# A change to a kernel

A Trainium2 kernel in raw Bass. Each change is traced through the code before it is run; then its result is given, and at the end why.

## The inputs

From the reference program:

~~~python
kernel_name = 'mk_vit_tower_d1_tok_img1024_r4_7af507'
~~~

The reference program's inputs, by name, type and shape:

~~~text
x: float32 [32, 3, 96, 96]
L0_tok_W: float32 [256, 768]
L0_tok_b: float32 [256]
L0_attn_Wq: float32 [256, 256]
L0_attn_bq: float32 [256]
L0_attn_Wk: float32 [256, 256]
L0_attn_bk: float32 [256]
L0_attn_Wv: float32 [256, 256]
L0_attn_bv: float32 [256]
L0_attn_Wo: float32 [256, 256]
L0_attn_bo: float32 [256]
L0_ffn_W_r: float32 [256, 256]
L0_ffn_W_k: float32 [256, 256]
L0_ffn_W_v: float32 [256, 256]
L0_ffn_mu_r: float32 [256]
L0_ffn_mu_k: float32 [256]
~~~

## The kernel

This version passes the check below.

~~~python
from contextlib import ExitStack
import concourse.bass as bass
from concourse import mybir
BATCH, CHANNELS, IMAGE, PATCH = 32, 3, 96, 16
GRID = IMAGE // PATCH
SEQ = GRID * GRID
TOKENS = BATCH * SEQ
PIXELS = CHANNELS * PATCH * PATCH
P = 128
DIM, HEADS = 256, 16
HEAD_DIM = DIM // HEADS
FC = DIM // P
PC = PIXELS // P
TILES = TOKENS // P
LN_EPS = 1e-5
MASKED = -1e38
GB = 8
GROUP = GB * SEQ
GROUPS = TOKENS // GROUP
HALF = P // 2
ROWS = HALF + SEQ
PAIRS = BATCH // 2
GP = GB // 2
QUAD = HALF // HEAD_DIM
HEAD_PAIRS = HEADS // 2
MIX_TILES = 3
MIX = MIX_TILES * P
MIXES = TILES // MIX_TILES
CONSTS = P + SEQ + QUAD
PIX_RAW = 4
W_TOK_PARTS = 3
HI, LO = 0, 1
PASSES = ((HI, LO), (LO, HI), (HI, HI))
INPUTS = ["patches", "w_tok", "w_k", "w_q", "w_v", "w_o", "w_fk", "w_r", "w_fv",
          "b_tok", "b_o", "columns", "consts"]
WK, WQ, WV, WO, WFK, WR, WFV = range(7)
W_ORDER = (WV, WK, WQ, WO, WFK, WR, WFV)
START = 10
STEPS = START + PAIRS + 12
SCHEDULE = [([], []) for _ in range(STEPS)]
def plan(step, place, *pieces):
    SCHEDULE[step][place].extend(pieces)
for g in range(GROUPS):
    at = 6 if g == 0 else START + GP * (g - 1)
    plan(at, 0, ("v", g, 0))
    plan(at, 1, ("v", g, 1))
    for c in range(FC):
        plan(at + 1 + c, 0, ("k", g, c))
        plan(at + 1 + c, 1, ("q", g, c))
    for n in range(GP):
        plan(at + (2, 3, 3, 4)[n], n % 2, ("vt", GP * g + n))
for t in range(TILES):
    at = START + 3 + -(-(t + 1) * P // (2 * SEQ))
    plan(at, 1, ("o", t))
    plan(at + 1, 0, ("norm", t))
    plan(at + 1, 1, ("t2", t))
for u, at in enumerate((START + 11, START + 16, START + 21)):
    plan(at, 0, ("mix", u, 0))
    plan(at + 1, 0, ("mix", u, 1))
    plan(at + 2, 0, ("fk", u, 0), ("r", MIX_TILES * u))
    plan(at + 2, 1, ("fk", u, 1), ("r", MIX_TILES * u + 1))
    plan(at + 3, 0, ("r", MIX_TILES * u + 2), ("fv", MIX_TILES * u))
    plan(at + 3, 1, ("fv", MIX_TILES * u + 1), ("fv", MIX_TILES * u + 2))
def vit_tower(nc, patches, w_tok, w_k, w_q, w_v, w_o, w_fk, w_r, w_fv,
              b_tok, b_o, columns, consts, out):
    f32, f32r, bf16 = mybir.dt.float32, mybir.dt.float32r, mybir.dt.bfloat16
    ALU, ACT, AX = mybir.AluOpType, mybir.ActivationFunctionType, mybir.AxisListType
    ctx = ExitStack()
    with ctx:
        def sb(name, shape, dt=f32, scope=ctx):
            return scope.enter_context(nc.sbuf_tensor(name, shape, dt))
        def sem(name):
            return ctx.enter_context(nc.semaphore(name))
        w = sb("w", [P, 7, 2, FC, DIM], f32r)
        tok_bias, o_bias = sb("tok_bias", [P, DIM]), sb("o_bias", [P, DIM])
        cols = sb("cols", [P, 5, FC])
        bq, bk, bv, mu = cols[:, 0, :], cols[:, 1, :], cols[:, 2, :], cols[:, 3:5, :]
        one_less_mu = sb("one_less_mu", [P, 2, FC])
        const = sb("const", [P, CONSTS])
        ident = const[:, 0:P]
        causal = const[:, P:P + SEQ]
        head_mask = const[:, P + SEQ:CONSTS]
        ident_bf = sb("ident_bf", [P, P], bf16)
        causal_bf = sb("causal_bf", [P, GB, SEQ], bf16)
        power = sb("power", [P, 1])
        h = sb("h", [P, TILES, DIM])
        stats = sb("stats", [P, 2, TILES, 6])
        moments = sb("moments", [P, 2, TILES, 2])
        var_eps = sb("var_eps", [P, 2, TILES])
        rstd = sb("rstd", [P, 2, TILES])
        normed = sb("normed", [P, 2, DIM])
        y1 = sb("y1", [P, 2, FC, TOKENS], f32r)
        y2 = sb("y2", [P, FC, TOKENS])
        attn = sb("attn", [P, 2, FC, TOKENS], f32r)
        qT = sb("qT", [P, 2, FC, 2, GROUP])
        k_raw = sb("k_raw", [P, FC, GROUP])
        km = sb("km", [P, 2, FC, QUAD, GROUP])
        vT = sb("vT", [P, FC, GB, 2, HALF])
        vb = sb("vb", [P, 2, GB, HEAD_PAIRS, 2 * HEAD_DIM])
        with ExitStack() as early:
            w_raw = sb("w_raw", [P, 7, FC, DIM], scope=early)
        diff = sb("diff", [P, 2, HEADS, SEQ])
        probs = sb("probs", [P, 3, HEADS, HALF])
        row_max = sb("row_max", [P, 2, HEADS])
        row_sum = sb("row_sum", [P, 2, HEADS])
        row_inv = sb("row_inv", [P, 2, HEADS])
        pT = sb("pT", [P, 2, HEAD_PAIRS, 2, SEQ])
        with ExitStack() as early:
            tok_w_raw = sb("tok_w_raw", [P, PC, DIM], scope=early)
            tok_w = sb("tok_w", [P, 2, PC, DIM], f32r, scope=early)
            pix_raw = sb("pix_raw", [P, PIX_RAW, PC, P], scope=early)
            pix = sb("pix", [P, 2, 2, PC, P], f32r, scope=early)
        mix_sum = sb("mix_sum", [P, 2, MIX])
        mixed = sb("mixed", [P, 2, 2, 2, FC, MIX], f32r)
        relu = sb("relu", [P, FC, MIX])
        square = sb("square", [P, FC, MIX])
        keys_sq = sb("keys_sq", [P, 2, FC, MIX], f32r)
        gate = sb("gate", [P, MIX_TILES, DIM])
        final = sb("final", [P, 2, DIM])
        bank = [ctx.enter_context(nc.psum_tensor(f"bank{i}", [P, 512], f32)) for i in range(8)]
        dma_pix = [sem(f"dma_pix{t}") for t in range(TILES)]
        dma_w = [sem(f"dma_w{n}") for n in range(7)]
        dma_wtok = [sem(f"dma_wtok{n}") for n in range(W_TOK_PARTS)]
        dma_const, dma_bias, dma_o_bias, dma_cols = sem("dma_const"), sem("dma_bias"), sem("dma_o_bias"), sem("dma_cols")
        probs_zeroed, bf_ready, less_ready, zeroed = (sem("probs_zeroed"), sem("bf_ready"), sem("less_ready"),
                                                      sem("zeroed"))
        wtok_hi, wtok_lo, w_hi, w_lo = sem("wtok_hi"), sem("wtok_lo"), sem("w_hi"), sem("w_lo")
        pix_hi, pix_lo, embedded, h_ready = sem("pix_hi"), sem("pix_lo"), sem("embedded"), sem("h_ready")
        bn_done, stats_ready, eps_added, rstd_ready = sem("bn_done"), sem("stats_ready"), sem("eps_added"), sem("rstd_ready")
        normed_ready, norm_transposed = sem("normed_ready"), sem("norm_transposed")
        y1_hi, y1_lo, y2_ready, resid_ready = sem("y1_hi"), sem("y1_lo"), sem("y2_ready"), sem("resid_ready")
        q_done, k_done, v_done, vt_done = sem("q_done"), sem("k_done"), sem("v_done"), sem("vt_done")
        q_ready, k_raw_ready, k_ready, k_last_ready = sem("q_ready"), sem("k_raw_ready"), sem("k_ready"), sem("k_last_ready")
        vT_ready, v_even_ready, v_odd_ready = sem("vT_ready"), sem("v_even_ready"), sem("v_odd_ready")
        scored, max_ready, diff_ready = sem("scored"), sem("max_ready"), sem("diff_ready")
        exp_ready, sum_ready, inv_ready, probs_ready = sem("exp_ready"), sem("sum_ready"), sem("inv_ready"), sem("probs_ready")
        probs_transposed, pT_ready = sem("probs_transposed"), sem("pT_ready")
        attended, attn_hi, attn_lo, projected = sem("attended"), sem("attn_hi"), sem("attn_lo"), sem("projected")
        scaled, mix_ready, mixed_hi, mixed_lo = sem("scaled"), sem("mix_ready"), sem("mixed_hi"), sem("mixed_lo")
        fk_done, relu_ready, square_ready, keys_hi, keys_lo = (sem("fk_done"), sem("relu_ready"), sem("square_ready"),
                                                               sem("keys_hi"), sem("keys_lo"))
        r_done, gate_ready, fv_done, gated, final_ready = (sem("r_done"), sem("gate_ready"), sem("fv_done"),
                                                           sem("gated"), sem("final_ready"))
        stored = [sem("stored_even"), sem("stored_odd")]
        S_BANKS, T_BANKS, O_BANK = (0, 1, 2), (4, 5), 3
        def dense_bank(kind, *a):
            if kind in ("k", "v"):
                return 6 + (a[1] if kind == "v" else 0)
            if kind == "q":
                return 7
            if kind == "vt":
                return 6 + a[0] % 2
            if kind == "o":
                return 6
            if kind == "t2":
                return 7
            if kind == "fk":
                return 6 + a[1] if a[0] < MIXES - 1 else 4 + a[1]
            if kind == "r":
                return 6 + a[0] % 2 if a[0] < 2 * MIX_TILES else a[0] % 3
            return 6 + a[0] % 2
        def pair_place(p):
            half, chunk, m = p // 4, (p // 2) % 2, p % 2
            return chunk, (half * 2 + m) * 32, chunk * 4 + half * 2 + m
        def value_heads(n, odd):
            b = bank[dense_bank("vt", n)][odd * HALF:(odd + 1) * HALF, :]
            return b.rearrange("p (b h o d) -> p b h o d", b=2, o=2, d=HEAD_DIM)[:, :, :, odd]
        def value_slots(n, odd):
            rows = vb[odd * HALF:(odd + 1) * HALF, (n // GP) % 2, 2 * (n % GP):2 * (n % GP) + 2]
            return rows[:, :, :, odd * HEAD_DIM:(odd + 1) * HEAD_DIM]
        block = ctx.enter_context(nc.Block())
        @block.sync
        def _(sp):
            def load_pixels(t):
                if t >= PIX_RAW:
                    sp.wait_ge(pix_lo, t - PIX_RAW + 1)
                sp.dma_start(pix_raw[:, t % PIX_RAW], patches[t]).then_inc(dma_pix[t], 16)
            def load_weight(n):
                sp.dma_start(w_raw[:, n], (w_k, w_q, w_v, w_o, w_fk, w_r, w_fv)[n]).then_inc(dma_w[n], 16)
            part = PC // W_TOK_PARTS
            for n in range(W_TOK_PARTS):
                sp.dma_start(tok_w_raw[:, n * part:(n + 1) * part], w_tok[:, n * part:(n + 1) * part]
                             ).then_inc(dma_wtok[n], 16)
                if n == 0:
                    load_pixels(0)
            for t in range(1, PIX_RAW):
                load_pixels(t)
                if t == 1:
                    sp.dma_start(tok_bias[:], b_tok.to_broadcast([P, DIM])).then_inc(dma_bias, 16)
                    sp.dma_start(const[:], consts).then_inc(dma_const, 16)
                load_weight((None, WV, WK, WQ)[t])
            sp.dma_start(cols[:], columns).then_inc(dma_cols, 16)
            for t in range(PIX_RAW, TILES):
                load_pixels(t)
                if t - PIX_RAW < 4:
                    load_weight(WO + t - PIX_RAW)
            sp.dma_start(o_bias[:], b_o.to_broadcast([P, DIM])).then_inc(dma_o_bias, 16)
            for t in range(TILES):
                sp.wait_ge(final_ready, t + 1)
                sp.dma_start(out[t * P:(t + 1) * P, :], final[:, t % 2]).then_inc(stored[t % 2], 16)
            sp.wait_ge(stored[0], 16 * (TILES - TILES // 2))
            sp.wait_ge(stored[1], 16 * (TILES // 2))
        @block.scalar
        def _(act):
            def weight_hi(n):
                n = W_ORDER[n]
                act.wait_ge(dma_w[n], 16)
                nc.scalar.activation(w[:, n, HI], w_raw[:, n], ACT.Copy).then_inc(w_hi, 1)
            def pixels_hi(t):
                act.wait_ge(dma_pix[t], 16)
                if t >= 2:
                    act.wait_ge(embedded, t - 1)
                nc.scalar.activation(pix[:, t % 2, HI], pix_raw[:, t % PIX_RAW], ACT.Copy).then_inc(pix_hi, 1)
            def y1_high(t):
                act.wait_ge(norm_transposed, t + 1)
                nc.scalar.activation(y1[:, HI, :, t * P:(t + 1) * P],
                                     bank[T_BANKS[t % 2]][:, 0:DIM].rearrange("p (c n) -> p c n", c=FC),
                                     ACT.Copy).then_inc(y1_hi, 1)
            def exponentials(i):
                act.wait_ge(diff_ready, 2 * i + 2)
                if i == 0:
                    act.wait_ge(probs_zeroed, 1)
                if i >= 3:
                    act.wait_ge(probs_transposed, 2 * (i - 2))
                nc.scalar.activation(probs[:, i % 3, :, 0:SEQ], diff[:, i % 2], ACT.Exp,
                                     scale=HEAD_DIM ** -0.5).then_inc(exp_ready, 1)
            def probs_out(i):
                for part in range(2):
                    act.wait_ge(probs_transposed, 2 * i + part + 1)
                    if i >= 2:
                        act.wait_ge(attended, i - 1)
                    nc.scalar.activation(pT[:, i % 2, 4 * part:4 * part + 4],
                                         bank[T_BANKS[part]][:, :].rearrange("p (h b q) -> p h b q", h=4, b=2)
                                         [:, :, :, 0:SEQ], ACT.Copy).then_inc(pT_ready, 1)
            def attention_high(i):
                act.wait_ge(attended, i + 1)
                nc.scalar.activation(attn[:, HI, :, i * 2 * SEQ:(i + 1) * 2 * SEQ],
                                     bank[O_BANK][:, 0:FC * 2 * SEQ].rearrange("p (c n) -> p c n", c=FC),
                                     ACT.Copy).then_inc(attn_hi, 1)
            def piece(kind, *a):
                if kind == "k":
                    g, c = a
                    act.wait_ge(k_done, FC * g + c + 1)
                    if g:
                        act.wait_ge(k_ready, FC * (g - 1) + c + 1)
                        act.wait_ge(k_last_ready, FC * (g - 1) + c + 1)
                    nc.scalar.activation(k_raw[:, c], bank[dense_bank("k", g, c)][:, 0:GROUP], ACT.Identity,
                                         bias=bk[:, c:c + 1]).then_inc(k_raw_ready, 1)
                if kind == "q":
                    g, c = a
                    act.wait_ge(q_done, FC * g + c + 1)
                    if g >= 2:
                        act.wait_ge(scored, 2 * GP * (g - 1))
                    for half in range(2):
                        rows = slice(half * HALF, (half + 1) * HALF)
                        last = nc.scalar.activation(qT[rows, g % 2, c, half], bank[dense_bank("q", g, c)][rows, 0:GROUP],
                                                    ACT.Identity, bias=bq[rows, c:c + 1])
                    last.then_inc(q_ready, 1)
                if kind == "v":
                    g, c = a
                    act.wait_ge(v_done, FC * g + c + 1)
                    if g:
                        act.wait_ge(vt_done, GP * g)
                    nc.scalar.activation(vT[:, c, :, :, 0:SEQ],
                                         bank[dense_bank("v", g, c)][:, 0:GROUP].rearrange("p (b k) -> p b k", b=GB)
                                         .unsqueeze(2).to_broadcast([P, GB, 2, SEQ]),
                                         ACT.Identity, bias=bv[:, c:c + 1]).then_inc(vT_ready, 1)
                if kind == "vt":
                    n, = a
                    act.wait_ge(vt_done, n + 1)
                    if n >= 2 * GP:
                        act.wait_ge(attended, n - 2 * GP + 1)
                    nc.scalar.activation(value_slots(n, 1), value_heads(n, 1), ACT.Copy).then_inc(v_odd_ready, 1)
                if kind == "t2":
                    t, = a
                    act.wait_ge(norm_transposed, TILES + t + 1)
                    nc.scalar.activation(y2[:, :, t * P:(t + 1) * P],
                                         bank[dense_bank("t2", t)][:, 0:DIM].rearrange("p (c n) -> p c n", c=FC),
                                         ACT.Copy).then_inc(y2_ready, 1)
                if kind == "mix":
                    u, which = a
                    for c in range(FC + 1):
                        n = 4 * u + FC * which + c
                        if c < FC:
                            act.wait_ge(y2_ready, MIX_TILES * (u + 1))
                            if n >= 2:
                                act.wait_ge(mixed_lo, n - 1)
                            nc.scalar.activation(mix_sum[:, n % 2], y2[:, c, u * MIX:(u + 1) * MIX], ACT.Copy,
                                                 scale=mu[:, which, c:c + 1]).then_inc(scaled, 1)
                        if c:
                            act.wait_ge(mix_ready, n)
                            if u >= 2:
                                act.wait_ge(*((fk_done, FC * (u - 1)), (r_done, MIX_TILES * (u - 1)))[which])
                            nc.scalar.activation(mixed[:, u % 2, which, HI, c - 1], mix_sum[:, (n - 1) % 2],
                                                 ACT.Copy).then_inc(mixed_hi, 1)
                if kind == "fk":
                    u, c = a
                    n = FC * u + c
                    act.wait_ge(fk_done, n + 1)
                    if u:
                        act.wait_ge(square_ready, n - FC + 1)
                        act.wait_ge(fv_done, MIX_TILES * u)
                    nc.scalar.activation(relu[:, c], bank[dense_bank("fk", u, c)][:, 0:MIX], ACT.Relu
                                         ).then_inc(relu_ready, 1)
                    act.wait_ge(relu_ready, n + 1)
                    nc.scalar.activation(keys_sq[:, HI, c], relu[:, c], ACT.Square).then_inc(keys_hi, 1)
                if kind == "r":
                    t, = a
                    act.wait_ge(r_done, t + 1)
                    if t >= MIX_TILES:
                        act.wait_ge(gated, t - MIX_TILES + 1)
                    nc.scalar.activation(gate[:, t % MIX_TILES], bank[dense_bank("r", t)][:, 0:DIM], ACT.Tanh,
                                         scale=0.5).then_inc(gate_ready, 1)
            part = PC // W_TOK_PARTS
            for step in range(STEPS):
                if step == 0:
                    for n in range(W_TOK_PARTS):
                        act.wait_ge(dma_wtok[n], 16)
                        nc.scalar.activation(tok_w[:, HI, n * part:(n + 1) * part],
                                             tok_w_raw[:, n * part:(n + 1) * part], ACT.Copy).then_inc(wtok_hi, 1)
                        if n == 0:
                            pixels_hi(0)
                if step < TILES - 1:
                    pixels_hi(step + 1)
                if step == 5:
                    act.wait_ge(dma_cols, 16)
                    act.wait_ge(zeroed, 4)
                if 1 <= step <= 7:
                    weight_hi(step - 1)
                if 2 <= step < TILES + 2:
                    y1_high(step - 2)
                i = step - START
                if 0 <= i - 3 < PAIRS:
                    probs_out(i - 3)
                if 0 <= i - 4 < PAIRS:
                    attention_high(i - 4)
                for p in SCHEDULE[step][0]:
                    piece(*p)
                if 0 <= i < PAIRS:
                    exponentials(i)
                for p in SCHEDULE[step][1]:
                    piece(*p)
        @block.gpsimd
        def _(pool):
            nc.gpsimd.memset(power[:], -0.5).then_inc(zeroed, 1)
            nc.gpsimd.memset(vT[:, :, :, :, SEQ:].rearrange("p c b o k -> p (c b o) k"), 0.0).then_inc(zeroed, 1)
            def weight_lo(n):
                pool.wait_ge(w_hi, n + 1)
                n = W_ORDER[n]
                nc.gpsimd.tensor_tensor(w[:, n, LO], w_raw[:, n], w[:, n, HI].bitcast(f32),
                                        ALU.subtract).then_inc(w_lo, 1)
            def rstds(which, t):
                n = which * TILES + t
                pool.wait_ge(stats_ready, n + 1)
                nc.gpsimd.tensor_scalar(var_eps[:, which, t:t + 1], moments[:, which, t, 1:2], LN_EPS, None,
                                        ALU.add).then_inc(eps_added, 1)
                pool.wait_ge(eps_added, n + 1)
                nc.gpsimd.tensor_tensor(rstd[:, which, t:t + 1], var_eps[:, which, t:t + 1], power[:],
                                        ALU.pow).then_inc(rstd_ready, 1)
            for step in range(STEPS):
                i = step - START
                if step < TILES:
                    if step == 0:
                        pool.wait_ge(zeroed, 2)
                    rstds(0, step)
                if step == 0:
                    nc.gpsimd.memset(qT[:], 0.0).then_inc(zeroed, 1)
                if step == 1:
                    nc.gpsimd.memset(vb[:], 0.0).then_inc(zeroed, 1)
                if 1 <= step <= 7:
                    weight_lo(step - 1)
                if 0 <= i - 1 < PAIRS:
                    j = i - 1
                    pool.wait_ge(inv_ready, j + 1)
                    nc.gpsimd.tensor_tensor(probs[:, j % 3, :, 0:SEQ], probs[:, j % 3, :, 0:SEQ],
                                            row_inv[:, j % 2].unsqueeze(2).to_broadcast([P, HEADS, SEQ]),
                                            ALU.mult).then_inc(probs_ready, 1)
                if 0 <= i < TILES:
                    pool.wait_ge(dma_o_bias, 16)
                    pool.wait_ge(normed_ready, i + 1)
                    nc.gpsimd.tensor_tensor(h[:, i], h[:, i], o_bias[:], ALU.add).then_inc(resid_ready, 1)
                for kind, *a in SCHEDULE[step][0] + SCHEDULE[step][1]:
                    if kind == "k":
                        g, c = a
                        pool.wait_ge(k_raw_ready, FC * g + c + 1)
                        if g >= 2:
                            pool.wait_ge(scored, 2 * GP * (g - 1))
                        nc.gpsimd.tensor_scalar(km[:, g % 2, c, QUAD - 1], k_raw[:, c], head_mask[:, QUAD - 1:QUAD], 0.0,
                                                ALU.mult, ALU.add).then_inc(k_last_ready, 1)
                    if kind == "o":
                        rstds(1, a[0])
        @block.vector
        def _(dve):
            def pixels_lo(t):
                dve.wait_ge(pix_hi, t + 1)
                nc.vector.tensor_tensor(pix[:, t % 2, LO], pix_raw[:, t % PIX_RAW], pix[:, t % 2, HI].bitcast(f32),
                                        ALU.subtract).then_inc(pix_lo, 1)
            def statistics(which, t):
                n = which * TILES + t
                dve.wait_ge(h_ready, n + 1)
                nc.vector.bn_stats(stats[:, which, t], h[:, t]).then_inc(bn_done, 1)
                dve.wait_ge(bn_done, n + 1)
                nc.vector.bn_aggr(moments[:, which, t], stats[:, which, t]).then_inc(stats_ready, 1)
            def normalise(which, t):
                n = which * TILES + t
                dve.wait_ge(rstd_ready, n + 1)
                if n >= 2:
                    dve.wait_ge(norm_transposed, n - 1)
                nc.vector.tensor_scalar(normed[:, n % 2], h[:, t], moments[:, which, t, 0:1],
                                        rstd[:, which, t:t + 1], ALU.subtract, ALU.mult).then_inc(normed_ready, 1)
            def y1_low(t):
                dve.wait_ge(y1_hi, t + 1)
                tokens = slice(t * P, (t + 1) * P)
                nc.vector.tensor_tensor(y1[:, LO, :, tokens],
                                        bank[T_BANKS[t % 2]][:, 0:DIM].rearrange("p (c n) -> p c n", c=FC),
                                        y1[:, HI, :, tokens].bitcast(f32), ALU.subtract).then_inc(y1_lo, 1)
            def softmax_scores(i, half):
                n = 2 * i + half
                scores = bank[S_BANKS[n % 3]][:, 0:8 * SEQ].rearrange("p (s k) -> p s k", k=SEQ)
                heads = slice(8 * half, 8 * half + 8)
                dve.wait_ge(scored, n + 1)
                nc.vector.tensor_reduce(row_max[:, i % 2, heads], scores, AX.X, ALU.max).then_inc(max_ready, 1)
                dve.wait_ge(max_ready, n + 1)
                if i >= 2:
                    dve.wait_ge(exp_ready, i - 1)
                nc.vector.tensor_tensor(diff[:, i % 2, heads], scores,
                                        row_max[:, i % 2, heads].unsqueeze(2).to_broadcast([P, 8, SEQ]),
                                        ALU.subtract).then_inc(diff_ready, 1)
            def softmax_sums(i):
                dve.wait_ge(exp_ready, i + 1)
                nc.vector.tensor_reduce(row_sum[:, i % 2], probs[:, i % 3, :, 0:SEQ], AX.X,
                                        ALU.add).then_inc(sum_ready, 1)
                dve.wait_ge(sum_ready, i + 1)
                if i >= 2:
                    dve.wait_ge(probs_ready, i - 1)
                nc.vector.reciprocal(row_inv[:, i % 2], row_sum[:, i % 2]).then_inc(inv_ready, 1)
            def attention_low(i):
                dve.wait_ge(attn_hi, i + 1)
                tokens = slice(i * 2 * SEQ, (i + 1) * 2 * SEQ)
                nc.vector.tensor_tensor(attn[:, LO, :, tokens],
                                        bank[O_BANK][:, 0:FC * 2 * SEQ].rearrange("p (c n) -> p c n", c=FC),
                                        attn[:, HI, :, tokens].bitcast(f32), ALU.subtract).then_inc(attn_lo, 1)
            def shifted(u):
                at, end, runs = u * MIX, (u + 1) * MIX, []
                while at < end:
                    q = at % SEQ
                    if q == 0 and end - at >= SEQ:
                        n = (end - at) // SEQ
                        runs.append((at + 1, n, SEQ - 1))
                        at += n * SEQ
                    else:
                        upto = min(end, at - q + SEQ)
                        at += q == 0
                        runs.append((at, 1, upto - at))
                        at = upto
                return runs
            def piece(kind, *a):
                if kind == "k":
                    g, c = a
                    dve.wait_ge(k_raw_ready, FC * g + c + 1)
                    if g >= 2:
                        dve.wait_ge(scored, 2 * GP * (g - 1))
                    for m in range(QUAD - 1):
                        last = nc.vector.tensor_scalar(km[:, g % 2, c, m], k_raw[:, c], head_mask[:, m:m + 1], None,
                                                       ALU.mult)
                    last.then_inc(k_ready, 1)
                if kind == "vt":
                    n, = a
                    dve.wait_ge(vt_done, n + 1)
                    if n >= 2 * GP:
                        dve.wait_ge(attended, n - 2 * GP + 1)
                    nc.vector.tensor_copy(value_slots(n, 0), value_heads(n, 0)).then_inc(v_even_ready, 1)
                if kind == "o":
                    t, = a
                    dve.wait_ge(projected, t + 1)
                    dve.wait_ge(resid_ready, t + 1)
                    nc.vector.tensor_tensor(h[:, t], bank[dense_bank("o", t)][:, 0:DIM], h[:, t],
                                            ALU.add).then_inc(h_ready, 1)
                    statistics(1, t)
                if kind == "norm":
                    normalise(1, a[0])
                if kind == "mix":
                    u, which = a
                    for c in range(FC):
                        n = 4 * u + FC * which + c
                        dve.wait_ge(scaled, n + 1)
                        for first, batches, length in shifted(u):
                            at = first - u * MIX
                            if batches > 1:
                                here = mix_sum[:, n % 2, at - 1:at - 1 + batches * SEQ]
                                before = y2[:, c, first - 1:first - 1 + batches * SEQ]
                                here = here.rearrange("p (b q) -> p b q", q=SEQ)[:, :, 1:]
                                before = before.rearrange("p (b q) -> p b q", q=SEQ)[:, :, 0:SEQ - 1]
                            else:
                                here, before = mix_sum[:, n % 2, at:at + length], y2[:, c, first - 1:first - 1 + length]
                            last = nc.vector.scalar_tensor_tensor(here, before, one_less_mu[:, which, c:c + 1], here,
                                                                  ALU.mult, ALU.add)
                        last.then_inc(mix_ready, 1)
                        dve.wait_ge(mixed_hi, n + 1)
                        nc.vector.tensor_tensor(mixed[:, u % 2, which, LO, c], mix_sum[:, n % 2],
                                                mixed[:, u % 2, which, HI, c].bitcast(f32),
                                                ALU.subtract).then_inc(mixed_lo, 1)
                if kind == "fk":
                    u, c = a
                    n = FC * u + c
                    dve.wait_ge(relu_ready, n + 1)
                    nc.vector.tensor_tensor(square[:, c], relu[:, c], relu[:, c], ALU.mult).then_inc(square_ready, 1)
                    dve.wait_ge(square_ready, n + 1)
                    dve.wait_ge(keys_hi, n + 1)
                    nc.vector.tensor_tensor(keys_sq[:, LO, c], square[:, c], keys_sq[:, HI, c].bitcast(f32),
                                            ALU.subtract).then_inc(keys_lo, 1)
                if kind == "fv":
                    t, = a
                    dve.wait_ge(fv_done, t + 1)
                    dve.wait_ge(gate_ready, t + 1)
                    if t >= 2:
                        dve.wait_ge(stored[t % 2], 16 * (t // 2))
                    nc.vector.scalar_tensor_tensor(final[:, t % 2], gate[:, t % MIX_TILES], 1.0,
                                                   bank[dense_bank("fv", t)][:, 0:DIM],
                                                   ALU.add, ALU.mult).then_inc(gated, 1)
                    dve.wait_ge(gated, t + 1)
                    nc.vector.scalar_tensor_tensor(final[:, t % 2], final[:, t % 2], 0.5, h[:, t],
                                                   ALU.mult, ALU.add).then_inc(final_ready, 1)
            part = PC // W_TOK_PARTS
            for step in range(STEPS):
                if step == 0:
                    for n in range(W_TOK_PARTS):
                        dve.wait_ge(wtok_hi, n + 1)
                        chunks = slice(n * part, (n + 1) * part)
                        nc.vector.tensor_tensor(tok_w[:, LO, chunks], tok_w_raw[:, chunks],
                                                tok_w[:, HI, chunks].bitcast(f32), ALU.subtract).then_inc(wtok_lo, 1)
                        if n == 0:
                            pixels_lo(0)
                    dve.wait_ge(dma_bias, 16)
                if step < TILES - 1:
                    pixels_lo(step + 1)
                if step < TILES:
                    dve.wait_ge(embedded, step + 1)
                    nc.vector.tensor_tensor(h[:, step], bank[S_BANKS[step % 3]][:, 0:DIM], tok_bias[:],
                                            ALU.add).then_inc(h_ready, 1)
                    statistics(0, step)
                if step == 5:
                    dve.wait_ge(dma_const, 16)
                    dve.wait_ge(dma_cols, 16)
                    nc.vector.tensor_copy(ident_bf[:], ident).then_inc(bf_ready, 1)
                    nc.vector.tensor_copy(causal_bf[:], causal.unsqueeze(1).to_broadcast([P, GB, SEQ])
                                          ).then_inc(bf_ready, 1)
                    nc.vector.tensor_scalar(one_less_mu[:], mu, -1.0, 1.0, ALU.mult, ALU.add).then_inc(less_ready, 1)
                if step == 9:
                    dve.wait_ge(w_lo, 7)
                    nc.vector.memset(probs[:], 0.0).then_inc(probs_zeroed, 1)
                if 1 <= step < TILES + 1:
                    normalise(0, step - 1)
                if 2 <= step < TILES + 2:
                    y1_low(step - 2)
                if step == START:
                    dve.wait_ge(less_ready, 1)
                i = step - START
                if 0 <= i < PAIRS:
                    softmax_scores(i, 0)
                if 0 <= i - 4 < PAIRS:
                    attention_low(i - 4)
                for p in SCHEDULE[step][0]:
                    piece(*p)
                if 0 <= i < PAIRS:
                    softmax_scores(i, 1)
                if 0 <= i - 1 < PAIRS:
                    softmax_sums(i - 1)
                for p in SCHEDULE[step][1]:
                    piece(*p)
        @block.tensor
        def _(pe):
            emptied = {b: () for b in range(8)}
            def claim(b, *reads):
                for semaphore, count in emptied[b]:
                    pe.wait_ge(semaphore, count)
                emptied[b] = reads
            def product(result, chunks, stationary, moving):
                for f in range(chunks):
                    for n, (a, b) in enumerate(PASSES):
                        last = nc.tensor.matmul(result, stationary(a, f), moving(b, f),
                                                start=(f == 0 and n == 0), stop=(f == chunks - 1 and n == 2))
                return last
            def embed(t):
                claim(S_BANKS[t % 3], (h_ready, t + 1))
                pe.wait_ge(pix_lo, t + 1)
                part = PC // W_TOK_PARTS
                for c in range(PC):
                    if t == 0 and c % part == 0:
                        pe.wait_ge(wtok_lo, c // part + 1)
                    for n, (a, b) in enumerate(PASSES):
                        last = nc.tensor.matmul(bank[S_BANKS[t % 3]][:, 0:DIM], pix[:, t % 2, a, c], tok_w[:, b, c],
                                                start=(c == 0 and n == 0), stop=(c == PC - 1 and n == 2))
                last.then_inc(embedded, 1)
            def transpose_norm(which, t, b):
                n = which * TILES + t
                pe.wait_ge(normed_ready, n + 1)
                for c in range(FC):
                    last = nc.tensor.transpose(bank[b][:, c * P:(c + 1) * P], normed[:, n % 2, c * P:(c + 1) * P], ident)
                last.then_inc(norm_transposed, 1)
            def score(i, half):
                n = 2 * i + half
                b = S_BANKS[n % 3]
                g, first = i // GP, (i % GP) * 2
                pe.wait_ge(q_ready, FC * (g + 1))
                pe.wait_ge(k_ready, FC * (g + 1))
                pe.wait_ge(k_last_ready, FC * (g + 1))
                claim(b, (diff_ready, n + 1))
                nc.tensor.matmul(bank[b][:, 0:8 * SEQ], ident_bf[:], causal_bf[:].rearrange("p s k -> p (s k)"),
                                 start=True, stop=False, skip_group_check=True)
                for c in range(FC):
                    for e in range(2):
                        tok = slice((first + e) * SEQ, (first + e + 1) * SEQ)
                        last = nc.tensor.matmul(bank[b][e * HALF:e * HALF + SEQ, c * 4 * SEQ:(c + 1) * 4 * SEQ],
                                                qT[:, g % 2, c, half, tok], km[:, g % 2, c, :, tok],
                                                start=False, stop=True, skip_group_check=True)
                last.then_inc(scored, 1)
            def transpose_probs(i):
                pe.wait_ge(probs_ready, i + 1)
                for part in range(2):
                    b = T_BANKS[part]
                    claim(b, (pT_ready, 2 * i + part + 1))
                    for p in range(4):
                        pair = probs[0:ROWS, i % 3, 8 * part + 2 * p:8 * part + 2 * p + 2]
                        last = nc.tensor.transpose(bank[b][:, p * P:p * P + ROWS], pair.rearrange("p h k -> p (h k)"),
                                                   ident[0:ROWS, 0:ROWS])
                    last.then_inc(probs_transposed, 1)
            def attend(i):
                pe.wait_ge(pT_ready, 2 * i + 2)
                pe.wait_ge(v_even_ready, i + 1)
                pe.wait_ge(v_odd_ready, i + 1)
                claim(O_BANK, (attn_lo, i + 1))
                for e in range(2):
                    for p in range(HEAD_PAIRS):
                        c, row, true_pair = pair_place(p)
                        last = nc.tensor.matmul(
                            bank[O_BANK][row:row + 32, (c * 2 + e) * SEQ:(c * 2 + e + 1) * SEQ],
                            vb[:, (i // GP) % 2, 2 * (i % GP) + e, true_pair], pT[:, i % 2, p, e], start=True, stop=True,
                            tile_position=(0, row), skip_group_check=True)
                last.then_inc(attended, 1)
            def piece(kind, *a):
                if kind == "norm" or kind == "mix":
                    return
                b = dense_bank(kind, *a)
                if kind in ("k", "q", "v"):
                    g, c = a
                    n, done, read = {"k": (WK, k_done, k_raw_ready), "q": (WQ, q_done, q_ready),
                                     "v": (WV, v_done, vT_ready)}[kind]
                    claim(b, (read, FC * g + c + 1))
                    pe.wait_ge(w_lo, W_ORDER.index(n) + 1)
                    pe.wait_ge(y1_lo, -(-(g + 1) * GROUP // P))
                    product(bank[b][:, 0:GROUP], FC, lambda x, f: w[:, n, x, f, c * P:(c + 1) * P],
                            lambda x, f: y1[:, x, f, g * GROUP:(g + 1) * GROUP]).then_inc(done, 1)
                if kind == "vt":
                    n, = a
                    claim(b, (v_even_ready, n + 1), (v_odd_ready, n + 1))
                    pe.wait_ge(vT_ready, FC * (n // GP + 1))
                    for e in range(2):
                        for c in range(FC):
                            last = nc.tensor.transpose(bank[b][:, (e * FC + c) * P:(e * FC + c + 1) * P],
                                                       vT[:, c, (2 * n + e) % GB].rearrange("p o k -> p (o k)"), ident)
                    last.then_inc(vt_done, 1)
                if kind == "o":
                    t, = a
                    claim(b, (h_ready, TILES + t + 1))
                    pe.wait_ge(w_lo, WO + 1)
                    pe.wait_ge(attn_lo, -(-(t + 1) * P // (2 * SEQ)))
                    product(bank[b][:, 0:DIM], FC, lambda x, f: attn[:, x, f, t * P:(t + 1) * P],
                            lambda x, f: w[:, WO, x, f]).then_inc(projected, 1)
                if kind == "t2":
                    t, = a
                    claim(b, (y2_ready, t + 1))
                    transpose_norm(1, t, b)
                if kind == "fk":
                    u, c = a
                    claim(b, (relu_ready, FC * u + c + 1))
                    pe.wait_ge(mixed_lo, 4 * u + FC)
                    product(bank[b][:, 0:MIX], FC, lambda x, f: w[:, WFK, x, f, c * P:(c + 1) * P],
                            lambda x, f: mixed[:, u % 2, 0, x, f]).then_inc(fk_done, 1)
                if kind == "r":
                    t, = a
                    u, at = t // MIX_TILES, (t % MIX_TILES) * P
                    claim(b, (gate_ready, t + 1))
                    pe.wait_ge(mixed_lo, 4 * u + 2 * FC)
                    product(bank[b][:, 0:DIM], FC, lambda x, f: mixed[:, u % 2, 1, x, f, at:at + P],
                            lambda x, f: w[:, WR, x, f]).then_inc(r_done, 1)
                if kind == "fv":
                    t, = a
                    u, at = t // MIX_TILES, (t % MIX_TILES) * P
                    claim(b, (gated, t + 1))
                    pe.wait_ge(keys_lo, FC * (u + 1))
                    product(bank[b][:, 0:DIM], FC, lambda x, f: keys_sq[:, x, f, at:at + P],
                            lambda x, f: w[:, WFV, x, f]).then_inc(fv_done, 1)
            for step in range(STEPS):
                if step < TILES:
                    embed(step)
                if step == 2:
                    pe.wait_ge(dma_const, 16)
                if 2 <= step < TILES + 2:
                    claim(T_BANKS[step % 2], (y1_lo, step - 1))
                    transpose_norm(0, step - 2, T_BANKS[step % 2])
                i = step - START
                if i == 0:
                    pe.wait_ge(bf_ready, 2)
                    pe.wait_ge(zeroed, 4)
                if 0 <= i < PAIRS:
                    score(i, 0)
                for p in SCHEDULE[step][0]:
                    piece(*p)
                if 0 <= i < PAIRS:
                    score(i, 1)
                for p in SCHEDULE[step][1]:
                    piece(*p)
                if 0 <= i - 3 < PAIRS:
                    attend(i - 3)
                if 0 <= i - 2 < PAIRS:
                    transpose_probs(i - 2)
def kernel(x, L0_tok_W, L0_tok_b, L0_attn_Wq, L0_attn_bq, L0_attn_Wk, L0_attn_bk, L0_attn_Wv, L0_attn_bv,
           L0_attn_Wo, L0_attn_bo, L0_ffn_W_r, L0_ffn_W_k, L0_ffn_W_v, L0_ffn_mu_r, L0_ffn_mu_k):
    import numpy as np
    import concourse.bacc as bacc
    from concourse.bass_utils import run_bass_kernel_spmd
    def weight(w, chunks):
        return np.ascontiguousarray(np.asarray(w).T.reshape(chunks, P, DIM).transpose(1, 0, 2))
    def column(v):
        return np.ascontiguousarray(np.asarray(v).reshape(FC, P).T)
    pixels = np.asarray(x).reshape(BATCH, CHANNELS, GRID, PATCH, GRID, PATCH).transpose(1, 3, 5, 0, 2, 4)
    pixels = pixels.reshape(PC, P, TILES, P).transpose(2, 1, 0, 3)
    row = np.arange(P)[:, None]
    blocked = (np.arange(SEQ)[None, :] > row % HALF) & (row % HALF < SEQ)
    consts = np.concatenate([np.eye(P), np.where(blocked, MASKED, 0.0),
                             row // HEAD_DIM % QUAD == np.arange(QUAD)[None, :]], axis=1).astype(np.float32)
    arrays = dict(zip(INPUTS, [
        np.ascontiguousarray(pixels), weight(L0_tok_W, PC),
        *(weight(w, FC) for w in (L0_attn_Wk, L0_attn_Wq, L0_attn_Wv, L0_attn_Wo, L0_ffn_W_k, L0_ffn_W_r, L0_ffn_W_v)),
        np.asarray(L0_tok_b).reshape(1, DIM), np.asarray(L0_attn_bo).reshape(1, DIM),
        np.ascontiguousarray(np.stack([column(v) for v in (L0_attn_bq, L0_attn_bk, L0_attn_bv, L0_ffn_mu_k,
                                                           L0_ffn_mu_r)], axis=1)), consts]))
    nc = bacc.Bacc("TRN2", target_bir_lowering=False, num_devices=1)
    args = [nc.dram_tensor(n, a.shape, mybir.dt.from_np(a.dtype), kind="ExternalInput").ap()
            for n, a in arrays.items()]
    out = nc.dram_tensor("out", (TOKENS, DIM), mybir.dt.float32, kind="ExternalOutput").ap()
    vit_tower(nc, *args, out)
    result = run_bass_kernel_spmd(nc, [arrays], core_ids=[0])
    return result.results[0]["out"].reshape(BATCH, SEQ, DIM)
~~~

## The check

Each version is built for the chip and then run in the instruction-level simulator with its race detector on. The run must end, and the outputs must be finite and agree with the reference within bounds. A version can fail by a data race, a semaphore race, a deadlock, NaN or inf, wrong values, a read of memory that it has not written, or a refusal by the build. The simulator fills memory that was never written with NaN and refuses most reads of bytes that still belong to an earlier tile.

## Change 1, to the kernel above

~~~diff
--- before.py
+++ after.py
@@ -49,18 +49,18 @@
         plan(at + 1 + c, 1, ("q", g, c))
     for n in range(GP):
         plan(at + (2, 3, 3, 4)[n], n % 2, ("vt", GP * g + n))
-for t in range(TILES):
-    at = START + 3 + -(-(t + 1) * P // (2 * SEQ))
-    plan(at, 1, ("o", t))
-    plan(at + 1, 0, ("norm", t))
-    plan(at + 1, 1, ("t2", t))
-for u, at in enumerate((START + 11, START + 16, START + 21)):
+for t, (at, place) in enumerate(((7, 0), (7, 1), (11, 0), (11, 1), (12, 1), (14, 1), (16, 1), (18, 1), (19, 1))):
+    plan(START + at, place, ("o", t))
+    plan(START + at + 1, place, ("norm", t))
+    plan(START + at + 1 + (place == 0), 1 - place, ("t2", t))
+for u, at in enumerate((START + 13, START + 17, START + 21)):
     plan(at, 0, ("mix", u, 0))
-    plan(at + 1, 0, ("mix", u, 1))
-    plan(at + 2, 0, ("fk", u, 0), ("r", MIX_TILES * u))
-    plan(at + 2, 1, ("fk", u, 1), ("r", MIX_TILES * u + 1))
-    plan(at + 3, 0, ("r", MIX_TILES * u + 2), ("fv", MIX_TILES * u))
-    plan(at + 3, 1, ("fv", MIX_TILES * u + 1), ("fv", MIX_TILES * u + 2))
+    plan(at + (u < 2), 0, ("mix", u, 1))
+    plan(at + 2, 0, ("fk", u, 0))
+    plan(at + 2, 1, ("fk", u, 1), ("r", MIX_TILES * u))
+    plan(at + 3, 0, ("r", MIX_TILES * u + 1), ("fv", MIX_TILES * u))
+    plan(at + 3, 1, ("r", MIX_TILES * u + 2), ("fv", MIX_TILES * u + 1))
+    plan(at + 4, 0, ("fv", MIX_TILES * u + 2))
 def vit_tower(nc, patches, w_tok, w_k, w_q, w_v, w_o, w_fk, w_r, w_fv,
               b_tok, b_o, columns, consts, out):
     f32, f32r, bf16 = mybir.dt.float32, mybir.dt.float32r, mybir.dt.bfloat16
@@ -142,23 +142,20 @@
         r_done, gate_ready, fv_done, gated, final_ready = (sem("r_done"), sem("gate_ready"), sem("fv_done"),
                                                            sem("gated"), sem("final_ready"))
         stored = [sem("stored_even"), sem("stored_odd")]
-        S_BANKS, T_BANKS, O_BANK = (0, 1, 2), (4, 5), 3
+        E_BANKS, S_BANKS, T_BANKS, O_BANK = (0, 1, 2), (0, 1), (4, 5), 3
         def dense_bank(kind, *a):
-            if kind in ("k", "v"):
-                return 6 + (a[1] if kind == "v" else 0)
-            if kind == "q":
-                return 7
-            if kind == "vt":
-                return 6 + a[0] % 2
+            if kind in ("k", "q", "v"):
+                return 7 if kind == "q" or (kind == "v" and a[1]) else 6
+            if kind == "vt" or kind == "t2":
+                return 2
             if kind == "o":
-                return 6
-            if kind == "t2":
-                return 7
+                return 6 + a[0] % 2 if a[0] < 4 else 7
             if kind == "fk":
-                return 6 + a[1] if a[0] < MIXES - 1 else 4 + a[1]
+                return 6 + a[1]
+            late = a[0] >= 2 * MIX_TILES
             if kind == "r":
-                return 6 + a[0] % 2 if a[0] < 2 * MIX_TILES else a[0] % 3
-            return 6 + a[0] % 2
+                return (6, 7, 2)[a[0] % 3] if not late else (0, 1, 2)[a[0] % 3]
+            return (2, 6, 7)[a[0] % 3] if not late else (4, 5, 3)[a[0] % 3]
         def pair_place(p):
             half, chunk, m = p // 4, (p // 2) % 2, p % 2
             return chunk, (half * 2 + m) * 32, chunk * 4 + half * 2 + m
@@ -395,10 +392,12 @@
                 dve.wait_ge(pix_hi, t + 1)
                 nc.vector.tensor_tensor(pix[:, t % 2, LO], pix_raw[:, t % PIX_RAW], pix[:, t % 2, HI].bitcast(f32),
                                         ALU.subtract).then_inc(pix_lo, 1)
-            def statistics(which, t):
+            def tile_stats(which, t):
                 n = which * TILES + t
                 dve.wait_ge(h_ready, n + 1)
                 nc.vector.bn_stats(stats[:, which, t], h[:, t]).then_inc(bn_done, 1)
+            def tile_moments(which, t):
+                n = which * TILES + t
                 dve.wait_ge(bn_done, n + 1)
                 nc.vector.bn_aggr(moments[:, which, t], stats[:, which, t]).then_inc(stats_ready, 1)
             def normalise(which, t):
@@ -416,7 +415,7 @@
                                         y1[:, HI, :, tokens].bitcast(f32), ALU.subtract).then_inc(y1_lo, 1)
             def softmax_scores(i, half):
                 n = 2 * i + half
-                scores = bank[S_BANKS[n % 3]][:, 0:8 * SEQ].rearrange("p (s k) -> p s k", k=SEQ)
+                scores = bank[S_BANKS[half]][:, 0:8 * SEQ].rearrange("p (s k) -> p s k", k=SEQ)
                 heads = slice(8 * half, 8 * half + 8)
                 dve.wait_ge(scored, n + 1)
                 nc.vector.tensor_reduce(row_max[:, i % 2, heads], scores, AX.X, ALU.max).then_inc(max_ready, 1)
@@ -476,7 +475,8 @@
                     dve.wait_ge(resid_ready, t + 1)
                     nc.vector.tensor_tensor(h[:, t], bank[dense_bank("o", t)][:, 0:DIM], h[:, t],
                                             ALU.add).then_inc(h_ready, 1)
-                    statistics(1, t)
+                    tile_stats(1, t)
+                    tile_moments(1, t)
                 if kind == "norm":
                     normalise(1, a[0])
                 if kind == "mix":
@@ -536,9 +536,16 @@
                     pixels_lo(step + 1)
                 if step < TILES:
                     dve.wait_ge(embedded, step + 1)
-                    nc.vector.tensor_tensor(h[:, step], bank[S_BANKS[step % 3]][:, 0:DIM], tok_bias[:],
+                    nc.vector.tensor_tensor(h[:, step], bank[E_BANKS[step % 3]][:, 0:DIM], tok_bias[:],
                                             ALU.add).then_inc(h_ready, 1)
-                    statistics(0, step)
+                if 1 <= step < TILES + 1:
+                    normalise(0, step - 1)
+                if step < TILES:
+                    tile_stats(0, step)
+                if 2 <= step < TILES + 2:
+                    y1_low(step - 2)
+                if step < TILES:
+                    tile_moments(0, step)
                 if step == 5:
                     dve.wait_ge(dma_const, 16)
                     dve.wait_ge(dma_cols, 16)
@@ -549,10 +556,6 @@
                 if step == 9:
                     dve.wait_ge(w_lo, 7)
                     nc.vector.memset(probs[:], 0.0).then_inc(probs_zeroed, 1)
-                if 1 <= step < TILES + 1:
-                    normalise(0, step - 1)
-                if 2 <= step < TILES + 2:
-                    y1_low(step - 2)
                 if step == START:
                     dve.wait_ge(less_ready, 1)
                 i = step - START
@@ -582,14 +585,14 @@
                                                 start=(f == 0 and n == 0), stop=(f == chunks - 1 and n == 2))
                 return last
             def embed(t):
-                claim(S_BANKS[t % 3], (h_ready, t + 1))
+                claim(E_BANKS[t % 3], (h_ready, t + 1))
                 pe.wait_ge(pix_lo, t + 1)
                 part = PC // W_TOK_PARTS
                 for c in range(PC):
                     if t == 0 and c % part == 0:
                         pe.wait_ge(wtok_lo, c // part + 1)
                     for n, (a, b) in enumerate(PASSES):
-                        last = nc.tensor.matmul(bank[S_BANKS[t % 3]][:, 0:DIM], pix[:, t % 2, a, c], tok_w[:, b, c],
+                        last = nc.tensor.matmul(bank[E_BANKS[t % 3]][:, 0:DIM], pix[:, t % 2, a, c], tok_w[:, b, c],
                                                 start=(c == 0 and n == 0), stop=(c == PC - 1 and n == 2))
                 last.then_inc(embedded, 1)
             def transpose_norm(which, t, b):
@@ -600,7 +603,7 @@
                 last.then_inc(norm_transposed, 1)
             def score(i, half):
                 n = 2 * i + half
-                b = S_BANKS[n % 3]
+                b = S_BANKS[half]
                 g, first = i // GP, (i % GP) * 2
                 pe.wait_ge(q_ready, FC * (g + 1))
                 pe.wait_ge(k_ready, FC * (g + 1))
~~~

### Trace

1. The diff, hunk by hunk.
 - Schedule: new steps and places for `o`, `norm`, `t2`, `mix`, `fk`, `r`, `fv`. The `vt` plan lines stay.
 - Banks: `E_BANKS` (0,1,2) for embedding, `S_BANKS` (0,1) for scores. `dense_bank` sends every `vt` and `t2` to bank 2, `o` to 6 and 7, and remaps `r` and `fv`.
 - Vector helper split: `statistics` becomes `tile_stats` (semaphore `bn_done`) and `tile_moments` (`stats_ready`), on `stats` and `moments`.
 - `softmax_scores`: bank from `half`.
 - `o` piece: calls both helpers.
 - Vector main loop: embedding read from `E_BANKS`; `normalise` and `y1_low` move up between the add, the stats and the moments.
 - Tensor `embed` and `score`: bank names follow.

2. Constants: SEQ = 36, TOKENS = 1152, TILES = 9, PAIRS = 16, GROUPS = 4, GP = 4, START = 10, STEPS = 22 + 16 = 38. Largest piece step: u = 2 at 31, so `fv` 8 lands in step 35, below 38. The table is not overrun.

3. Does the moved Vector code in steps 0 to 9 block? Step 3 by hand: `pixels_lo(4)`, wait `embedded` 4, add into `h[:, 3]`. Then `normalise(0, 2)` waits `rstd_ready` 3, which Pool gives after `tile_moments(0, 2)` of step 2, and `norm_transposed` 1, given by Tensor in step 2. `tile_stats(0, 3)` waits `h_ready` 4. `y1_low(1)` waits `y1_hi` 2, which needs `transpose_norm(0, 1, ...)`. Tensor issues that in step 3 after `embed(3)`, whose `pix_lo` 4 was given in Vector step 2, and it needs `normed_ready` 2, given in Vector step 2. `tile_moments(0, 3)` waits `bn_done` 4. Everything needed lies earlier, and each read-after-write on Vector keeps its own wait: `h_ready` for stats, `bn_done` for moments, and `rstd_ready` behind `stats_ready` for normalise.

4. First trip and last trip. Step 0 does the add, stats and moments only, with no normalise. Step 9 does `normalise(0, 8)` and `y1_low(7)`; step 10 does `y1_low(8)`. The guards match the old ones.

5. Bank 2 handover from embedding to `vt`. `embed(8)` uses `E_BANKS[2]` = 2 in step 8 and records `(h_ready, 9)`. `vt` 0 comes later in step 8, and `claim` waits for `h_ready` 9, raised by the Vector add of step 8 before its pieces. That transition is ordered.

6. Now the `vt` order within a group, since all four share bank 2. The line is `plan(at + (2, 3, 3, 4)[n], n % 2, ("vt", GP * g + n))`. For g = 0, at = 6:
 - n = 0: step 8, place 0.
 - n = 1: step 9, place 1.
 - n = 2: step 9, place 0.
 - n = 3: step 10, place 1.
 Every engine walks place 0 before place 1, so the issue order is 0, 2, 1, 3. The question is whether the counts survive that order on one bank.

7. Tensor side. `vt` 0 writes bank 2, `vt_done` becomes 1, and `emptied[2] = ((v_even_ready, 1), (v_odd_ready, 1))`. `vt` 2 in step 9, place 0 waits for both at 1, which Vector and Scalar give in step 8. It writes, `vt_done` becomes 2, and `emptied[2]` becomes `(v_even_ready, 3), (v_odd_ready, 3)`, from `n + 1`. `vt` 1 in step 9, place 1 calls `claim(2, ...)` and waits for `v_even_ready >= 3`.

8. Vector side. In step 9, place 0 piece `vt` 2 runs `dve.wait_ge(vt_done, n + 1)`, thus `vt_done >= 3`. The count is 2; the third increment belongs to Tensor's `vt` 1. Vector therefore sits before the copy that would raise `v_even_ready` from 1 to 2. Scalar has `act.wait_ge(vt_done, n + 1)` with the same 3, and `v_odd_ready` stays at 1.

9. The cycle: Tensor waits for `v_even_ready` 3 before `vt` 1, Vector waits for `vt_done` 3 before `vt` 2, and only Tensor's `vt` 1 raises that. Nothing else increments these semaphores. Formerly `6 + a[0] % 2` put `vt` 2 on bank 6 and `vt` 1 on bank 7; the claim on bank 7 then named the reader of `q(0, 1)`, so `vt` 1 went ahead and `vt_done` reached 3. Mapping both to bank 2 closes the loop. The waits are static and the queues run in program order, so no timing avoids it.

10. Could the inputs to that point stop earlier or race? v(0,0) and v(0,1) in step 6 wait `y1_lo` 3, given in Vector step 4, and `w_lo` 1. k and q in steps 7 and 8 use banks 6 and 7 with claims on `vT_ready`, `k_raw_ready` and `q_ready`. `vt` 0 is read by Vector on partitions 0-63 and Scalar on 64-127. The Trainium skill's page on PSUM says different quadrants of one bank may be accessed together, so that read pair is clean.

11. The remaining schedule, `t2` against `norm`. For t = 1, (at, place) = (7, 1): `norm` 1 goes to step 18, place 1, while `t2` gets `START + at + 1 + (place == 0)` = 18, place 0. Tensor in step 18, place 0 waits `normed_ready` 9 + 1 + 1 = 11. Vector reaches `norm` 1 only after `softmax_scores(8, 1)`, which waits `scored` 18, raised by `score(8, 1)`, issued on Tensor after its place 0 pieces. That would be a second cycle, met later.

12. Scores on banks 0 and 1: `score(0, 0)` claims bank 0 behind `(h_ready, 7)` from `embed(6)`, and `score(0, 1)` claims bank 1 behind `(h_ready, 8)`. After that each half claims its own bank with `(diff_ready, n + 1)`, and the Vector reader uses the same `S_BANKS[half]`. This part closes.

13. Weighing: the bank 2 cycle of step 9 is certain and comes first, before any score. The step 18 cycle is certain too but would never be reached. No race, NaN or illegal operand was found ahead of them, and both cycles are of the same kind. The forecast is a hang, with Tensor on `v_even_ready` 3 and Vector and Scalar on `vt_done` 3.

Verdict before the run: it deadlocks (chance of passing: 2 in 100).

### Result

The version deadlocked.

~~~text
DeadlockException: Deadlock detected!
simulate(): machine quiescent with 12 timeline(s) still parked — deadlock:
  Core 0: PE waits for DVE, DVE waits for PE.
  Core 0: PE is stuck at I-1753 (EventSemaphore, just before kernel.py:663): v_even_ready (Sem154) is 1 and must be >= 3. DVE I-903 (TensorCopy, kernel.py:471) would add 1, but DVE is stuck at it; 14 more instructions would add to it.
  Core 0: DVE is stuck at I-903 (TensorCopy, kernel.py:471): vt_done (Sem148) is 2 and must be >= 3. PE I-1757 (Matmult, kernel.py:663) would add 1, but comes 4 instructions after I-1753, where PE is stuck; 13 more instructions would add to it.
  Core 0: ACT is stuck at I-182 (Activation, kernel.py:270): vt_done (Sem148) is 2 and must be >= 3. PE I-1757 (Matmult, kernel.py:663) would add 1, but comes 4 instructions after I-1753, where PE is stuck; 13 more instructions would add to it.
~~~

## Trying a fix

Steps 6 to 9 found this: I-1753 is the claim of `vt` 1, parked at `v_even_ready` 1 of 3; DVE I-903 and ACT I-182 need `vt_done` 3 of 2. One bank needs `vt` issued in index order. Step 11's misplaced `t2` needs mending too: its step offset tests the wrong place.

~~~diff
--- before.py
+++ after.py
@@ -49,9 +49,9 @@
         plan(at + 1 + c, 1, ("q", g, c))
     for n in range(GP):
-        plan(at + (2, 3, 3, 4)[n], n % 2, ("vt", GP * g + n))
+        plan(at + (2, 3, 3, 4)[n], n // 2, ("vt", GP * g + n))
 for t, (at, place) in enumerate(((7, 0), (7, 1), (11, 0), (11, 1), (12, 1), (14, 1), (16, 1), (18, 1), (19, 1))):
     plan(START + at, place, ("o", t))
     plan(START + at + 1, place, ("norm", t))
-    plan(START + at + 1 + (place == 0), 1 - place, ("t2", t))
+    plan(START + at + 1 + (place == 1), 1 - place, ("t2", t))
 for u, at in enumerate((START + 13, START + 17, START + 21)):
     plan(at, 0, ("mix", u, 0))
~~~

`vt` now runs 0, 1, 2, 3, so every claim names readers already issued. Each `t2` follows its `norm` by one place, in index order; `t2` 8 lands in step 31, place 0, ahead of `mix` 2. `v(1, 0)` on Scalar still waits for `vt` 3 of step 10, place 1, which Tensor reaches unaided. The risk is a miscounted handover on bank 2, 6 or 7 among `o`, `fk`, `r` and `fv`; a walk through step 35 found none. Chance of passing: 91 in 100.

The patched version passed the check.

The pass confirms that both edits together let the program run through, with change 1's banks, split Vector helpers and piece steps kept, except that each `t2` moves by one step. It was not run on a chip. The patch cures the fault: it swaps the places of the second and third `vt` of each group, and gives up no part of the change. Neither hunk was tested alone, so the need for the `t2` hunk rests on the recount of step 11.

## Why change 1 failed

The rule comes from the code: `claim` and the readers' waits use counts of `n + 1`, so pieces of one kind that share a bank have to be issued in order of n. What protected the order 0, 2, 1, 3 before the change was `6 + a[0] % 2`: `vt` 1 went to bank 7, claimed behind `q` (0, 1). By the code, the waits are fixed in each engine's program, so a chip would hang too (not run).

The trace in hindsight. The forecast of a hang was right, and steps 6 to 9 decided it. Step 11's second cycle was never reached in the failing version, since step 9 stops first, but it recounts correctly from the code. The patched version does not have it: its offset `(place == 1)` moves `t2` 1 to step 19 place 0 and `t2` 0 to step 18 place 1. The first result left the score banks of step 12 unsettled; the patched version keeps them and passes.

To carry over. When pieces that used alternating PSUM banks are moved onto one bank, list their issue order from the schedule and compare it with the index-based counts in the claims and the readers' waits. An order such as 0, 2, 1 that two banks tolerated can become a cycle.
